# A change to a kernel

A Trainium2 kernel in Tile. Each change is traced through the code before it is run; then its result is given, and at the end why.

## The inputs

From the reference program:

~~~python
kernel_name = 'mk_decoder_preln_d1_seqx_r4_23ee3c'
~~~

The reference program's inputs, by name, type and shape:

~~~text
x: float32 [4, 512, 512]
ctx_512: float32 [4, 512, 128]
L0_attn_weight_qkv: float32 [3072, 512]
L0_attn_weight_proj: float32 [512, 2048]
L0_ffn_gate_w: float32 [8, 512]
L0_ffn_w1: float32 [8, 352, 512]
L0_ffn_w2: float32 [8, 352, 512]
L0_ffn_w3: float32 [8, 512, 352]
L0_ffn_sw1: float32 [704, 512]
L0_ffn_sw2: float32 [704, 512]
L0_ffn_sw3: float32 [512, 704]
~~~

## The kernel

This version passes the check below. Parts that the changes do not touch are left out, as marked.

~~~python
from contextlib import ExitStack
import concourse.bass as bass
import concourse.tile as tile
from concourse import mybir
from concourse.masks import make_causal_mask, make_identity
from concourse._compat import with_exitstack
F32 = mybir.dt.float32
BF16 = mybir.dt.bfloat16
AF = mybir.ActivationFunctionType
ALU = mybir.AluOpType
AX = mybir.AxisListType
PSUM = bass.MemoryType.PSUM
P = 128
B, S, HID = 4, 512, 512
NT = S // P
NC = HID // P
NKV, QPG, D = 4, 4, 128
XKV, XG, XD = 8, 4, 16
E, I = 8, 352
IS = 2 * I
NI = -(-IS // P)
TT = B * NT
NTILE = 36
PAIRS = E // 2
SINGLE = NTILE - PAIRS
I32 = mybir.dt.int32
IC = [(0, 128), (128, 128), (256, 96)]
EPS = 1e-5
MASK = -3.0e38
# ... lines 30 to 45 left out
):
    nc = tc.nc
    const = ctx.enter_context(tc.tile_pool(name="const", bufs=1))
    xpool = ctx.enter_context(tc.tile_pool(name="xpool", bufs=1))
    small = ctx.enter_context(tc.tile_pool(name="small", bufs=4))
    ident = const.tile([P, P], F32, tag="ident", name="ident")
    make_identity(nc, ident)
    masks = const.tile([P, NT, P], F32, tag="masks", name="masks")
    make_causal_mask(nc, masks[:, 0, :], mask_val=MASK)
    ones16 = const.tile([P, P], BF16, tag="ones16", name="ones16")
    nc.gpsimd.memset(ones16, 1.0)
    tri16 = const.tile([P, P], BF16, tag="tri16", name="tri16")
# ... lines 58 to 61 left out
        fill=0.0,
# ... lines 63 to 66 left out
    back = const.tile([P, TT], F32, tag="back", name="back")
# ... lines 68 to 74 left out
    rowsum = const.tile([P, TT], I32, tag="rowsum", name="rowsum")
    nc.gpsimd.iota(rowsum, pattern=[[0, B], [P // NT, NT]], base=0, channel_multiplier=1)
    rownum = const.tile([P, TT], F32, tag="rownum", name="rownum")
    mults = const.tile([P, TT], F32, tag="mults", name="mults")
# ... lines 79 to 85 left out
    tileno = const.tile([P, NTILE], F32, tag="tileno", name="tileno")
# ... lines 87 to 93 left out
    mhalf = const.tile([P, NT], F32, tag="mhalf", name="mhalf")
    nc.gpsimd.memset(mhalf, -0.5)
    before = const.tile([P, E, E], F32, tag="before", name="before")
# ... lines 97 to 101 left out
        fill=0.0,
# ... lines 103 to 106 left out
    pinned_mm, pinned = True, False
    class Ordered:
        def __init__(self, engine, always=False):
            self.engine, self.always = engine, always
        def __getattr__(self, name):
            def call(*args, **kw):
                i = getattr(self.engine, name)(*args, **kw)
                if self.always or pinned or pinned_mm and self is tensor:
                    tc.keep_in_program_order(i)
                return i
            return call
# ... lines 118 to 121 left out
    xb = [xpool.tile([P, NT, HID], F32, tag=f"x{b}", name=f"x{b}") for b in range(B)]
    def norm_parts(b, dst, vector, gpsimd, engine):
        mv = small.tile([P, NT, 2], F32, tag="mv", name=f"mv{b}")
        def moments(s):
            st = small.tile([P, 6], F32, tag="st", name=f"st{b}_{s}")
            vector.bn_stats(st, xb[b][:, s, :])
            vector.bn_aggr(mv[:, s, :], st)
        rstd = small.tile([P, NT], F32, tag="rstd", name=f"rstd{b}")
        def scale():
            vector.tensor_scalar(rstd, mv[:, :, 1], EPS, None, ALU.add)
            gpsimd.tensor_tensor(rstd, rstd, mhalf, ALU.pow)
        def apply(s):
            engine.tensor_scalar(
                dst(s),
                xb[b][:, s, :],
                mv[:, s, 0:1],
                rstd[:, s : s + 1],
                ALU.subtract,
                ALU.mult,
            )
# ... lines 142 to 146 left out
    QSCALE = float(1.0 / D**0.5)
    Q = 32
    CELL = [0, 4, 7, 9]
    def lay(s):
        r = Q * s
        return [(0, r, P - r)] + ([(P - r, 0, r)] if r else [])
    def more_masks():
        for s in range(1, NT):
            n = P - Q * s
            fixed_pool.tensor_copy(masks[:, s, :], masks[:, 0, :])
            fixed_pool.memset(masks[:n, s, n:], 0.0)
            for p in range(n, P, Q):
                fixed_pool.memset(masks[p : p + Q, s, :n], MASK)
    def rows_of_tiles():
        fixed.tensor_scalar(rowsum, rowsum, P - 1, None, ALU.bitwise_and)
        fixed.tensor_copy(rownum, rowsum)
    SIDE = [
# ... lines 164 to 170 left out
    fpool = ctx.enter_context(tc.tile_pool(name="ffn", bufs=1))
    dram = ctx.enter_context(tc.tile_pool(name="dram", bufs=1, space=bass.MemoryType.DRAM))
    normed = dram.tile([B * S + 1, HID], F32, tag="normed", name="normed")
    late_pj = ctx.enter_context(ExitStack())
    pj = late_pj.enter_context(tc.tile_pool(name="proj", bufs=1, side="right"))
    late_wp = ctx.enter_context(ExitStack())
    wp = late_wp.enter_context(tc.tile_pool(name="wattn", bufs=1))
    NB = 4
    cqTs, ckTs, vpad, ctxs = [], [], [], []
    cxn = cxnT = ctxT = rows0 = rows1 = None
    def heads(t):
        return t.rearrange("(h r) s -> h r s", r=32)
    def quarter(t, n):
        return t[:, n * P : (n + 1) * P]
    def five(tag, name, parts=(1,) * 5):
        t = wp.tile([P, 5 * S], F32, tag=tag, name=name)
        ends = [S * sum(parts[:k]) for k in range(len(parts) + 1)]
        return [t[:, i:j] for i, j in zip(ends, ends[1:])]
    def load_context(b, t):
        ctxs.append(t.rearrange("p (s d) -> p s d", s=NT))
        sync.dma_start(ctxs[b], cx[b].rearrange("(s p) d -> p s d", p=P))
    def turn_context(b, t):
        for s in range(NT):
            tensor.transpose(quarter(t, s), ctxs[b][:, s, :], ident)
        scalar.copy(ctxT, t)
    def turn_tokens(s, xn, t):
        for c in range(NC):
            tensor.transpose(quarter(t, c), xn[:, c * P : (c + 1) * P], ident)
        scalar.copy(
            cxnT[:, :, s * P : (s + 1) * P], t.rearrange("p (c d) -> p c d", c=NC)
        )
    def pad_values(b):
        gpsimd.tensor_copy(
            vpad[b % 2][:, :, :, 0:XD],
            ctxs[b].rearrange("p s (k d) -> p s k d", d=XD),
        )
    def prepare(n):
        b, kv = divmod(n, XKV)
        q, k = heads(cqTs[n % NB]), heads(ckTs[n % NB])
        r = (kv % 2) * 64
        if n >= NB:
            sync.dma_start(q[:, XD, :], rows0)
        for h in range(XG):
            sync.dma_start(
                q[h, 0:XD, :], cxnT[r + h * XD : r + (h + 1) * XD, kv // 2, :]
            )
            sync.dma_start(k[h, 0:XD, :], ctxT[kv * XD : (kv + 1) * XD, :])
    with ExitStack() as ph:
        p2 = ph.enter_context(tc.tile_pool(name="a2", bufs=2))
        ps = ph.enter_context(tc.tile_pool(name="aps", bufs=2, space=PSUM))
# ... lines 221 to 225 left out
        wv = wp.tile([P, NC, NKV, D], F32, tag="wv", name="wv")
        wqk, wpr = [], []
        for g in range(NKV):
            t = wp.tile([P, NC, (QPG + 1) * D], F32, tag=f"wqk{g}", name=f"wqk{g}")
# ... lines 230 to 237 left out
            t = pj.tile([P, QPG, HID], F32, tag=f"wpr{g}", name=f"wpr{g}")
# ... lines 239 to 251 left out
        xns, xnTs, vs, v4s, kTs, qTs, turned, outs = {}, {}, {}, {}, {}, {}, {}, {}
        def norm(b, name):
            xns[b] = []
            def inputs(s):
                xns[b].append(p2.tile([P, HID], F32, tag="xn", name=f"{name}_{s}"))
                return xns[b][s]
            return norm_parts(b % B, inputs, fixed, nc.gpsimd, fixed)
        def norm_first():
            xns[0], parts = [], []
            def moments(s):
                st = small.tile([P, 6], F32, tag="st", name=f"fst{s}")
                mv = small.tile([P, 2], F32, tag="fmv", name=f"fmv{s}")
                rstd = small.tile([P, 1], F32, tag="frstd", name=f"frstd{s}")
                vector.bn_stats(st, xb[0][:, s, :])
                vector.bn_aggr(mv, st)
                vector.tensor_scalar(rstd, mv[:, 1:2], EPS, None, ALU.add)
                fixed_pool.tensor_tensor(rstd, rstd, mhalf[:, 0:1], ALU.pow)
                parts.append((mv, rstd))
            def apply(s):
                mv, rstd = parts[s]
                xn = p2.tile([P, HID], F32, tag="xn", name=f"xn0_{s}")
                vector.tensor_scalar(
                    xn, xb[0][:, s, :], mv[:, 0:1], rstd, ALU.subtract, ALU.mult
                )
                xns[0].append(xn)
# ... lines 277 to 282 left out
        def turn(b, s):
            if s == 0:
                xnTs[b] = p2.tile([P, NC, S], F32, tag="xnT", name=f"xnT{b}", bufs=1)
            t = ps.tile([P, NC, P], F32, tag="mm", name=f"xt{b}_{s}")
            for c in range(NC):
                tensor.transpose(t[:, c, :], xns[b][s][:, c * P : (c + 1) * P], ident)
            nc.scalar.copy(xnTs[b][:, :, s * P : (s + 1) * P], t)
        def product(name, operands, done):
            held = []
            def job(k, lhsT, rhs):
                if k == 0:
                    held.append(ps.tile([P, S], F32, tag="mm", name=name))
                tensor.matmul(
                    held[0], lhsT=lhsT, rhs=rhs, start=k == 0, stop=k == len(operands) - 1
                )
                if k == len(operands) - 1:
                    done(held[0])
# ... lines 300 to 303 left out
        def values(b):
            jobs = []
            vs[b] = dram.tile([NKV, Q, S // Q, D], F32, tag=f"vs{b}", name=f"vs{b}")
            for s in range(NT):
                def done(t, s=s):
                    v = p2.tile([P, HID], F32, tag="xn", name=f"v{b}_{s}")
                    nc.scalar.copy(v, t)
                    for k in range(P // Q):
                        nc.sync.dma_start(
                            vs[b][:, :, s * (P // Q) + k, :].rearrange("g r d -> r g d"),
                            v[k * Q : (k + 1) * Q].rearrange("r (g d) -> r g d", g=NKV),
                        )
# ... lines 316 to 327 left out
        def spread(b, g):
            v4 = p2.tile([P, S // Q, D], F32, tag="v4", name=f"v4_{b}_{g}", bufs=1)
            for a in range(P // Q):
                nc.sync.dma_start(v4[a * Q : (a + 1) * Q], vs[b][g])
            v4s[b, g] = v4
        def project(b, g, h):
            def done(t):
                if h == QPG:
                    kT = p2.tile([P, S], F32, tag="kT", name=f"kT{b}_{g}")
                    nc.scalar.copy(kT, t)
                    kTs[b, g] = kT
                else:
                    qT = p2.tile([P, S], F32, tag="qT", name=f"qT{b}_{g}_{h}", bufs=3)
                    nc.scalar.mul(qT, t, QSCALE)
                    qTs[b, g, h] = qT
            return product(
                f"pq{b}_{g}_{h}",
                [(wqk[g][:, c, h * D : (h + 1) * D], xnTs[b][:, c, :]) for c in range(NC)],
                done,
            )
# ... lines 348 to 360 left out
        def scores(u):
            b, g, h = u
            qT, kT = qTs.pop(u), kTs[b, g]
            pr = [
                p2.tile(
# ... lines 366 to 373 left out
            nmx = small.tile([P, NT], F32, tag="nmx", name=f"nmx{b}_{g}_{h}")
            sm = small.tile([P, NT], F32, tag="sm", name=f"sm{b}_{g}_{h}")
            def part(i):
                n = (i + 1) * P
                sc = ps.tile([P, S], F32, tag="sc", name=f"sc{b}_{g}_{h}_{i}")
# ... lines 379 to 394 left out
            def divide():
                rs = small.tile([P, NT], F32, tag="rs", name=f"rs{b}_{g}_{h}")
                fixed.reciprocal(rs, sm)
                for i in range(NT):
                    fixed.tensor_scalar(pr[i], pr[i], rs[:, i : i + 1], None, ALU.mult)
            def turn_blocks():
                if h == 0:
                    turned[b, g] = p2.tile(
# ... lines 403 to 415 left out
        def bank_of(a, name):
            return ps.tile([P, QPG, NT, Q], F32, tag=f"po{a}", name=name, bufs=1)
        def attend(b, g):
# ... lines 419 to 443 left out
            o = pj.tile([P, QPG, S], F32, tag="oT", name=f"oT{b}_{g}", bufs=NKV)
# ... lines 445 to 455 left out
        idle = ps.tile([P, S], F32, tag="sc", name="idle")
        bank_of(0, "unused")
        def keep_busy(count):
            for _ in range(count):
                tensor.transpose(idle[:, 0:P], ident, ident)
        for s, count in enumerate((20, 8, 9, 4)):
# ... lines 462 to 468 left out
        for job in project(0, 0, QPG) + project(0, 0, 0):
            job()
        more_masks()
        waiting, ahead, norms = values(0), [], []
        def enter_tile(s):
            t = ps.tile([P, S], F32, tag="mm", name=f"tx0_{s}")
            if s < 0:
                turn_context(0, t)
            else:
                turn_tokens(s, xns[B][s], t)
        def claim_queries():
            nonlocal cqTs
            *cqTs, t = five("wqk0", "cq")
            load_context(0, t)
        def claim_keys():
            nonlocal ckTs, ctxT
            *ckTs, ctxT = five("wqk1", "ck")
        def claim_values():
            nonlocal rows0, rows1
            *some, t = five("wqk2", "cv", (2, 2, 1))
            vpad.extend(v.rearrange("p (s k d) -> p s k d", s=NT, k=XKV) for v in some)
            rows0, rows1 = t[0:XG], t[32 : 32 + XG]
            nc.gpsimd.memset(rows0, 0.0)
            nc.gpsimd.memset(rows1, 1.0)
            nc.sync.dma_start(normed[B * S : B * S + 1], rows0[0:1, :])
        def claim_tokens():
            nonlocal cxnT
            cxnT = wp.tile([P, NC, S], F32, tag="wv", name="cxnT")
        def clear(some, n):
            for t in some()[2 * n : 2 * n + 2]:
                nc.gpsimd.memset(t, 0.0)
        def clear_values(n):
            nc.gpsimd.memset(vpad[n], 0.0)
            nc.gpsimd.memset(vpad[n][:, :, :, XD : XD + 1], 1.0)
        def ones():
            for t in ckTs:
                nc.sync.dma_start(heads(t)[:, XD, :], rows1)
# ... lines 506 to 518 left out
        for _ in range(2):
            waiting.pop(0)()
        PRB = [2, 2, 1, 1]
        owed = len(waiting)
        LAST = (0, 1, 1, 2)
        later = []
        def quota(b, g, h):
            if b == 0:
                return ((5, 5, 4, 0) if g == 0 else (3, 5, 5, 3))[h]
            if b < B - 1 or g == 0:
                return ((3, 7, 6, 4) if g == 0 else (3, 6, 6, 4))[h]
            return NT if n == len(units) - 1 else LAST[h] + (n > len(units) - 6)
        for n, u in enumerate(units):
# ... lines 532 to 534 left out
            if b > 0 and (g, h) == (0, 0):
                begun = len(waiting) % NC
                waiting[begun:begun] = values(b)
                owed = begun + NT * NC
            if b == B - 1 and g * QPG + h > 10:
# ... lines 540 to 550 left out
            if whole:
                left = len(waiting) % NC
                count = left + (NC if left < 2 else 0) + 2
            some = waiting[:count]
            del waiting[: len(some)]
            owed -= len(some)
            early_turn = turns and not whole
            def fill(*lists):
                for jobs in lists:
                    if jobs:
                        jobs.pop(0)()
                        return
            for k in range(NT):
                between[k]()
                if turns:
                    turns.pop(0)()
                    if whole and k == 1:
                        norms.pop(0)()
                        norms.pop(0)()
                if k == 1:
                    for job in later:
                        job()
                if k == 0 and early_turn:
                    fill(some, ahead)
                elif not whole:
                    fill(ahead, some)
            later = [divide, turn_blocks]
            if n == 0:
                rows_of_tiles()
            if len(norms) > 2 or norms and b == B - 1 and g * QPG + h > 12:
                norms.pop(0)()
            if whole:
                ahead = project(b + 1, 0, QPG) + project(b + 1, 0, 0)
                while len(some) > 2:
                    fill(some)
            elif h == QPG - 1 and len(ahead) >= NC:
                for _ in range(max(1, len(some) - 2)):
                    fill(some)
            if h == 0 and n > 0:
                while ahead:
                    fill(ahead)
                fill(some)
                b_, g_, _ = units[n - 1]
                attend(b_, g_)
                waiting += output(b_, g_)
                if g > 0:
                    spread(b, g)
            while ahead or some:
                fill(ahead, some)
            if (g, h) == (0, 2):
                spread(b, 0)
            if b == B - 1:
                for job in early.get((g, h), []):
                    job()
        for job in later + waiting:
            job()
        prepare(0)
        attend(B - 1, NKV - 1)
        last_outs = [outs[B - 1, g] for g in range(NKV)]
    probs = fpool.tile([P, TT, E], F32, tag="probs", name="probs")
    ranks = fpool.tile([P, TT, E], F32, tag="ranks", name="ranks")
    COL = P // NC
    gate = fpool.tile([P, NC, COL], F32, tag="gate", name="gate")
    stack = fpool.tile([P, E], F32, tag="stack", name="stack")
    HALF = P // 2
    late_sh = ctx.enter_context(ExitStack())
    def open_shared():
        nonlocal sh, sw12, swl, sw3, hT
        sh = late_sh.enter_context(tc.tile_pool(name="shared", bufs=1, side="right"))
        sw12 = sh.tile([P, NC, 2, IS - HALF], F32, tag="sw12", name="sw12")
        swl = sh.tile([P, NC, 2, HALF], F32, tag="swl", name="swl")
        sw3 = sh.tile([P, NI, HID], F32, tag="sw3", name="sw3")
        hT = [sh.tile([P, S], F32, tag=f"hT{j}", name=f"shT{j}") for j in range(NI)]
        w12 = [w.rearrange("(c p) i -> p c i", p=P) for w in (sw1T, sw2T)]
        moves = []
        for j in range(NI - 1):
            cols = slice(j * P, (j + 1) * P)
            moves += [(sw12[:, :, k, cols], w12[k][:, :, cols]) for k in range(2)]
        moves += [(swl[:, :, k, :], w12[k][:, :, IS - HALF :]) for k in range(2)]
        moves += [(sw3[:, j, :], sw3T[j * P : (j + 1) * P]) for j in range(NI - 1)]
        moves.append((sw3[HALF:, NI - 1, :], sw3T[IS - HALF :]))
        return [lambda to=to, of=of: sync.dma_start(to, of) for to, of in moves]
    sh = sw12 = swl = sw3 = hT = None
    fnTs = {}
    soon = []
    def group(jobs, bank, name, operands, done):
        held = []
        for k, (lhsT, rhs) in enumerate(operands):
            def job(k=k, lhsT=lhsT, rhs=rhs):
                if k == 0:
                    held.append(bank(name))
                tensor.matmul(
                    held[0], lhsT=lhsT, rhs=rhs, start=k == 0, stop=k == len(operands) - 1
                )
                if k == len(operands) - 1:
                    done(held[0])
            jobs.append(job)
    def add_to(b, s, store=False):
        def add(t):
            xs = xb[b][:, s, :]
            vector.tensor_tensor(xs, t, xs, ALU.add)
            if store:
                for p, r, n in lay(s):
                    sync.dma_start(out[b, s * P + r : s * P + r + n, :], xs[p : p + n])
        return add
    def shared_jobs(b, bank):
        jobs = []
        fn = fnTs[b]
        for j in range(NI - 1):
            sl = []
            def gate_(t, j=j, sl=sl):
                sl.append(sh.tile([P, S], F32, tag="sl", name=f"sl{b}_{j}", bufs=2))
                scalar.activation(sl[0], t, AF.Tanh, scale=0.5)
                vector.scalar_tensor_tensor(sl[0], sl[0], 1.0, t, ALU.add, ALU.mult)
            def mul(t, j=j, sl=sl):
                vector.scalar_tensor_tensor(hT[j], t, 0.5, sl[0], ALU.mult, ALU.mult)
            for k, done in enumerate((gate_, mul)):
                group(
                    jobs,
                    bank,
                    f"sh{b}_{j}_{k}",
                    [
                        (sw12[:, c, k, j * P : (j + 1) * P], fn[:, c, :])
                        for c in range(NC)
                    ],
                    done,
                )
        def both(t):
            sl = sh.tile([P, S], F32, tag="sl", name=f"sl{b}_l", bufs=2)
            scalar.activation(sl[:HALF], t[:HALF], AF.Tanh, scale=0.5)
            vector.scalar_tensor_tensor(
                sl[HALF:], sl[:HALF], 1.0, t[:HALF], ALU.add, ALU.mult
            )
            soon.append(
                lambda: vector.scalar_tensor_tensor(
                    hT[NI - 1][HALF:], t[HALF:], 0.5, sl[HALF:], ALU.mult, ALU.mult
                )
            )
        group(
            jobs,
            bank,
            f"sh{b}_l",
            [(swl[:, c].rearrange("p k i -> p (k i)"), fn[:, c, :]) for c in range(NC)],
            both,
        )
        for s in range(NT):
            cols = slice(s * P, (s + 1) * P)
            group(
                jobs,
                bank,
                f"sy{b}_{s}",
                [(hT[j][:, cols], sw3[:, j, :]) for j in range(NI - 1)]
                + [(hT[NI - 1][HALF:, cols], sw3[HALF:, NI - 1, :])],
                add_to(b, s, True),
            )
        return jobs
    with ExitStack() as ph:
        p1 = ph.enter_context(tc.tile_pool(name="c1", bufs=1))
        p2 = ph.enter_context(tc.tile_pool(name="c2", bufs=2))
        ps = ph.enter_context(tc.tile_pool(name="cps", bufs=1, space=PSUM))
        NU = B * XKV
        xn, *more = five("wqk3", "cxn", (4, 1))
        xn = xn.rearrange("p (s d) -> p s d", s=NT)
        for b in range(2, B):
            more.append(p1.tile([P, S], F32, tag=f"ctx{b}", name=f"ctx{b}"))
# ... lines 716 to 724 left out
        def single(name):
            return ps.tile([P, S], F32, tag="s1", name=name, bufs=3)
        def enter(b):
            parts = norm_parts(b, lambda s: xn[:, s, :], vector, gpsimd, gpsimd)
            apply = parts[NT + 1 :]
            parts[NT + 1 :] = [lambda: [job() for job in apply]]
            return parts + [lambda: pad_values(b)], [
                lambda: turn_context(b, single(f"tc{b}"))
            ] + [
                lambda s=s: turn_tokens(s, xn[:, s, :], single(f"tx{b}_{s}"))
                for s in range(NT)
            ]
        nmxs = {}
        def row_maxima(n, step, mm, tag="s1"):
            q, k = cqTs[n % NB], ckTs[n % NB]
            s, gp = divmod(step, 2)
            if step == 0:
                nmxs[n] = p2.tile([P, NT, XG], F32, tag="nmx", name=f"cnmx{n}")
            scs = [
                ps.tile([P, S], F32, tag=tag, name=f"s1_{n}_{step}_{i}", bufs=3)
                for i in range(2)
            ]
            for i in range(2):
                r = 32 * (2 * gp + i)
                mm.append(
                    lambda i=i, r=r: tensor.matmul(
                        scs[i],
                        lhsT=q[r : r + 32, s * P : (s + 1) * P],
                        rhs=k[r : r + 32, :],
                        start=True,
                        stop=True,
                    )
                )
            def reduce():
                for i in range(2):
                    h = 2 * gp + i
                    vector.tensor_reduce(
                        nmxs[n][:, s, h : h + 1], scs[i], AX.X, ALU.max, negate=True
                    )
            return reduce
        def shift(n):
            t = single(f"tm{n}")
            tensor.transpose(
                t[: NT * XG, 0:P], nmxs.pop(n).rearrange("p s h -> p (s h)"), ident
            )
            m = p2.tile([NT * XG, P], F32, tag="m", name=f"cm{n}")
            vector.tensor_copy(m, t[: NT * XG, 0:P])
            q = heads(cqTs[n % NB])
            for s in range(NT):
                sync.dma_start(
                    q[:, XD, s * P : (s + 1) * P], m[s * XG : (s + 1) * XG, :]
                )
        def weights(n, step, mm, tag="s2"):
            q, k = cqTs[n % NB], ckTs[n % NB]
            t, gp = step // 2, 1 - step % 2
            scs = [
                ps.tile([P, S], F32, tag=tag, name=f"s2_{n}_{step}_{i}", bufs=3)
                for i in range(2)
            ]
            ws = [
                p2.tile([P, S], F32, tag="w", name=f"w{n}_{step}_{i}", bufs=10)
                for i in range(2)
            ]
            for i in range(2):
                r = 32 * (2 * gp + i)
                mm.append(
                    lambda i=i, r=r: tensor.matmul(
                        scs[i],
                        lhsT=k[r : r + 32, t * P : (t + 1) * P],
                        rhs=q[r : r + 32, :],
                        start=True,
                        stop=True,
                    )
                )
            def exps():
                for i in range(2):
                    scalar.activation(ws[i], scs[i], AF.Exp, scale=1.0 / XD**0.5)
            return ws, exps
        def gather(n, po, ws, t):
            b, kv = divmod(n, XKV)
            for h in range(XG):
                tensor.matmul(
                    po[32 * h : 32 * (h + 1), :],
                    lhsT=vpad[b % 2][:, t, kv, :],
                    rhs=ws[h],
                    start=t == 0,
                    stop=t == NT - 1,
                )
        def take(n, po):
            oT = p2.tile([P, S], F32, tag="oT", name=f"coT{n}")
            scalar.copy(oT, po)
            return oT
        def add_heads(n, oT):
            b, kv = divmod(n, XKV)
            t = single(f"to{n}")
            for s in range(NT):
                tensor.transpose(quarter(t, s), oT[:, s * P : (s + 1) * P], ident)
            t = t.rearrange("p (s g d) -> p s g d", s=NT, d=32)
            rs = p2.tile([P, NT, XG], F32, tag="rs", name=f"crs{n}")
            vector.reciprocal(rs, t[:, :, :, XD])
            o = p2.tile([P, NT, XG, XD], F32, tag="o", name=f"co{n}")
# ... lines 826 to 833 left out
        def route(b):
            parts = norm_parts(
                b, lambda s: xn[:, s, :], vector, gpsimd, vector if b == B - 1 else gpsimd
            )
            apply = parts[NT + 1 :]
            parts[NT + 1 :] = [lambda: [job() for job in apply]]
            def tokens(s):
                if s == 0:
                    fnTs[b] = sh.tile([P, NC, S], F32, tag="fnT", name=f"fnT{b}")
# ... lines 843 to 855 left out
        def logits(b, bank, then):
            held = []
            def chunks():
                t = bank(f"lc{b}")
                for c in range(NC):
                    tensor.matmul(
                        t[c * COL : (c + 1) * COL, :],
                        lhsT=gate[:, c, :],
                        rhs=fnTs[b][:, c, :],
                        start=True,
                        stop=True,
                    )
                held.append(p1.tile([P, S], F32, tag="lc", name=f"lcs{b}"))
                scalar.copy(held[0], t)
            def sums():
                t = bank(f"lg{b}")[:, 0 : NT * E].rearrange("p (s e) -> p s e", e=E)
                for s in range(NT):
                    tensor.matmul(
                        t[:, s, :],
                        lhsT=held[0][:, s * P : (s + 1) * P],
                        rhs=stack,
                        start=True,
                        stop=True,
                    )
                then(t)
            return [chunks, lambda: None, sums, lambda: None]
        def choose(b, lg):
            full = [P, NT, E, E]
            mx = small.tile([P, NT], F32, tag="gmx", name=f"gmx{b}")
            pb = p1.tile([P, NT, E], F32, tag="pb", name=f"pb{b}", bufs=2)
            gt = p1.tile(full, F32, tag="gt", name=f"gt{b}")
            ge = p1.tile(full, F32, tag="ge", name=f"ge{b}")
            mine = pb.unsqueeze(3).to_broadcast(full)
            theirs = pb.unsqueeze(2).to_broadcast(full)
            these = slice(b * NT, (b + 1) * NT)
            def exp():
                vector.tensor_reduce(mx, lg, AX.X, ALU.max)
                vector.tensor_tensor(
                    pb, lg, mx.unsqueeze(2).to_broadcast([P, NT, E]), ALU.subtract
                )
                scalar.activation(pb, pb, AF.Exp)
            def divide():
                vector.tensor_reduce(mx, pb, AX.X, ALU.add)
                vector.reciprocal(mx, mx)
                vector.tensor_tensor(
                    pb, pb, mx.unsqueeze(2).to_broadcast([P, NT, E]), ALU.mult
                )
                vector.tensor_copy(probs[:, these, :], pb)
            def compare():
                vector.tensor_tensor(gt, theirs, mine, ALU.is_gt)
                vector.tensor_tensor(ge, theirs, mine, ALU.is_ge)
            def count():
                vector.tensor_tensor(
                    ge, ge, before.unsqueeze(1).to_broadcast(full), ALU.mult
                )
                vector.tensor_tensor(gt, gt, ge, ALU.max)
                vector.tensor_reduce(ranks[:, these, :], gt, AX.X, ALU.add)
            exp()
            return [divide, compare, count]
        LAG = 14
        SWAP = 8 * XKV + 24
        spare = ["fill", "s2", "s2", "s2"]
        def bank(name):
            tag = "fill" if busy else spare[0]
            spare.append(spare.pop(0))
            return ps.tile([P, S], F32, tag=tag, name=name, bufs=3 if tag == "s2" else 1)
        jobs, fill, po, last, oT = [], [], None, None, None
        for s in range(NT):
            group(
                fill,
                bank,
                f"pl{s}",
                [
                    (last_outs[g][h][:, s * P : (s + 1) * P], wpr[g][:, h, :])
                    for g in range(0 if s > 0 else NKV - 1, NKV)
                    for h in range(QPG)
                ],
                add_to(B - 1, s),
            )
        def run(some, count):
            for job in some[:count]:
                if job is not None:
                    job()
            del some[:count]
        busy = True
        moments, turn = [], []
        pinned = True
        def catch_up():
            run(soon, len(soon))
        def finish(pair):
            gather(*pair)
            return (pair[0], take(*pair[:2])) if pair[3] == NT - 1 else None
        for i in range(0, LAG, 2):
            n, step = divmod(i, 8)
            mm = []
            after = [row_maxima(n, step + k, mm, f"s{k + 1}") for k in range(2)]
            run(mm, 4)
            run(after, 2)
            run(fill, 2)
            if n > 0 and step == 0:
                shift(n - 1)
            if step == 2:
                prepare(n + 1)
        for i in range(LAG, NU * 8):
            n, step = divmod(i, 8)
            m, mstep = divmod(i - LAG, 8)
            whole = step % 2 == 0
            if i == SWAP:
                run(fill, len(fill))
                late_pj.close()
                loads = open_shared()
            mm1, mm2 = [], []
            ws, exps = weights(m, mstep, mm2)
            reduce = row_maxima(n, step, mm1)
            for j in range(2):
                mm2[j]()
                mm1[j]()
            exps()
            reduce()
            catch_up()
            if whole:
                run(fill, -(-2 * len(fill) // (SWAP - i)) if i < SWAP else 2)
            elif last is not None:
                oT = finish(last) or oT
            if step == 0:
                shift(n - 1)
            if n < NU - 1 and step == 3:
                prepare(n + 1)
            b, u = divmod(n, XKV)
            if b < B - 1:
                if u == XKV - 3 and step == 0:
                    moments, turn = enter(b + 1)
                if u >= XKV - 3 and moments:
                    run(moments, 1)
                if whole and (u == XKV - 2 and step > 3 or u == XKV - 1):
                    run(turn, 1 if u == XKV - 2 or step == 0 else 2)
            if mstep == 0:
                nextpo = ps.tile([P, S], F32, tag="po", name=f"cpo{m}")
            if whole:
                held = ws
            else:
                po = nextpo
                last = (m, po, ws + held, mstep // 2)
            if oT is not None and mstep == 4:
                add_heads(*oT)
                if oT[0] % XKV == XKV - 1:
                    b = oT[0] // XKV
                    parts, tokens = route(b)
                    jobs += [None] + parts + [None] * (2 if b > 0 else 1)
                    for job in tokens:
                        jobs += [(job,)] + [None] * (b > 0)
                    def more(b=b):
                        fill.extend(logits(b, bank, lambda lg: jobs.extend(choose(b, lg))))
                        fill.extend(shared_jobs(b, bank))
                    jobs.append(more)
                oT = None
            if jobs and not isinstance(jobs[0], tuple):
                run(jobs, 1)
            elif jobs and whole:
                jobs.pop(0)[0]()
            if i > SWAP:
                run(loads, 1)
        for i in range(NU * 8 - LAG, NU * 8, 2):
            m, mstep = divmod(i, 8)
            mm = []
            ws, exps = zip(*[weights(m, mstep + k, mm, f"s{2 - k}") for k in range(2)])
            run(mm, 4)
            run(list(exps), 2)
            catch_up()
            run(fill, 2)
            if i == NU * 8 - LAG:
                shift(NU - 1)
            oT = finish(last) or oT
            if mstep == 0:
                po = ps.tile([P, S], F32, tag="po", name=f"cpo{m}")
            last = (m, po, ws[1] + ws[0], mstep // 2)
            if mstep == 2:
                add_heads(*oT)
                oT = None
            run(jobs, 2)
        run(fill, 4)
        oT = finish(last)
        busy = False
        run(fill, 4)
        add_heads(*oT)
        run(jobs, len(jobs))
        parts, tokens = route(B - 1)
        run(parts, len(parts))
        while len(fill) > 20:
            run(fill, 1)
            catch_up()
        chosen = []
        parts = logits(B - 1, single, lambda lg: chosen.extend(choose(B - 1, lg)))
        for s in range(NT):
            tokens[s]()
            run(fill, 3)
        chunks, _, sums, _ = parts
        chunks()
        run(fill, 4)
        sums()
        run(chosen, len(chosen))
        run(fill, len(fill))
        pinned = pinned_mm = False
    late_wp.close()
    wall = ctx.enter_context(tc.tile_pool(name="wall", bufs=1))
    w1all = wall.tile([P, E, NC, I], F32, tag="w1all", name="w1all")
    w2all = wall.tile([P, E, NC, I], F32, tag="w2all", name="w2all")
    slots, gains = [], []
    with ExitStack() as ph:
        ps = ph.enter_context(tc.tile_pool(name="dps", bufs=1, space=PSUM))
        pd = ph.enter_context(ExitStack())
        p2 = pd.enter_context(tc.tile_pool(name="d2", bufs=1))
        jobs = shared_jobs(
            B - 1, lambda name: ps.tile([P, S], F32, tag="fill", name=name, bufs=4)
        )
        EARLY = 2 * NC
        for job in jobs[:EARLY]:
            job()
        sel = p2.tile([P, TT, E], BF16, tag="sel", name="sel")
        nc.vector.tensor_scalar(sel, ranks, 1.5, None, ALU.is_lt)
        column = p2.tile([P, P], F32, tag="column", name="column")
# ... lines 1077 to 1083 left out
        pos = ps.tile([P, TT, E], F32, tag="pos", name="pos")
# ... lines 1085 to 1093 left out
        tot = ps.tile([P, E], F32, tag="tot", name="tot")
# ... lines 1095 to 1098 left out
        full = p2.tile([P, E, TT], F32, tag="full", name="full")
# ... lines 1100 to 1107 left out
        ntile = p2.tile([P, E], F32, tag="ntile", name="ntile")
        nc.vector.tensor_reduce(ntile, full, AX.X, ALU.add)
        ahead = p2.tile([P, E, E], F32, tag="ahead", name="ahead")
# ... lines 1111 to 1113 left out
        first = p2.tile([P, E], F32, tag="first", name="first")
        nc.vector.tensor_reduce(first, ahead, AX.X, ALU.add)
        end = p2.tile([P, E], F32, tag="end", name="end")
        nc.vector.tensor_tensor(end, first, ntile, ALU.add)
        behind = p2.tile([P, E], F32, tag="behind", name="behind")
        nc.vector.tensor_scalar(behind, ntile, float(P), None, ALU.mult)
        half = p2.tile([P, E], F32, tag="half", name="half")
# ... lines 1121 to 1124 left out
        nth = p2.tile([P, E], F32, tag="nth", name="nth")
        nc.vector.tensor_reduce(nth, ahead, AX.X, ALU.add)
        shift = p2.tile([P, E], F32, tag="shift", name="shift")
# ... lines 1128 to 1132 left out
        last = back[:, TT - E :]
# ... lines 1134 to 1144 left out
        its = p2.tile([P, E], F32, tag="its", name="its")
        nc.vector.tensor_reduce(its, ahead, AX.X, ALU.add)
        past = p2.tile([P, NTILE, E], F32, tag="past", name="past")
# ... lines 1148 to 1153 left out
        whose = p2.tile([P, NTILE], F32, tag="whose", name="whose")
        nc.vector.tensor_reduce(whose, past, AX.X, ALU.add)
        owner = fpool.tile([P, SINGLE], I32, tag="owner", name="owner")
# ... lines 1157 to 1165 left out
        owners = fpool.tile([P, E], I32, tag="owners", name="owners")
        nc.vector.tensor_scalar(owners, its, float(E - 1), None, ALU.min)
        rare = fpool.tile([P, 1], I32, tag="rare", name="rare")
        nc.vector.tensor_tensor(rare, its[:, 0:1], its[:, 1:2], ALU.min)
        nc.vector.tensor_scalar(first, first, float(P), None, ALU.mult)
        slot = p2.tile([P, TT, E], F32, tag="slot", name="slot")
# ... lines 1172 to 1174 left out
        over = p2.tile([P, TT, E], F32, tag="over", name="over")
# ... lines 1176 to 1182 left out
        for k in range(2):
            mine = p2.tile([P, TT, E], F32, tag="mine", name=f"mine{k}")
# ... lines 1185 to 1187 left out
            at = p2.tile([P, TT], F32, tag="at", name=f"at{k}")
            nc.vector.tensor_reduce(at, mine, AX.X, ALU.add)
            t = fpool.tile([P, TT], I32, tag=f"slots{k}", name=f"slots{k}")
# ... lines 1191 to 1195 left out
            t = fpool.tile([P, TT], F32, tag=f"gains{k}", name=f"gains{k}")
# ... lines 1197 to 1199 left out
        both = p2.tile([P, TT2], I32, tag="both", name="both")
# ... lines 1201 to 1203 left out
        for op, value in ((ALU.bitwise_and, P - 1), (ALU.arith_shift_right, 7)):
            i = p2.tile([P, TT2], I32, tag=f"i{value}", name=f"i{value}")
            nc.vector.tensor_scalar(i, both, value, None, op)
            f = p2.tile([P, TT2], F32, tag=f"f{value}", name=f"f{value}")
# ... lines 1208 to 1210 left out
        pick = ps.tile([P, 5, NTILE], F32, tag="pick", name="pick")
        for k in range(2):
            half = slice(k * TT, (k + 1) * TT)
            at_place = p2.tile([P, TT, P], BF16, tag="at_place", name=f"at_place{k}")
            in_tile = p2.tile([P, TT, NTILE], BF16, tag="in_tile", name=f"in_tile{k}")
            nums = p2.tile([P, TT, 5, NTILE], BF16, tag="nums", name=f"nums{k}")
# ... lines 1217 to 1241 left out
            for i in range(3):
                g = p2.tile([P, TT], BF16, tag=f"g{i}", name=f"g{k}_{i}")
# ... lines 1244 to 1250 left out
                if i < 2:
                    left = p2.tile([P, TT], F32, tag=f"left{i}", name=f"left{k}_{i}")
# ... lines 1253 to 1262 left out
        own = p2.tile([P, NTILE], F32, tag="own", name="own")
        nc.vector.tensor_scalar(own, pick[:, 0], float(B * S), None, ALU.add)
        picked = fpool.tile([P, NTILE], I32, tag="picked", name="picked")
        nc.vector.scalar_tensor_tensor(picked, pick[:, 1], float(P), own, ALU.mult, ALU.add)
        by_half = []
        for k in range(2):
            t = fpool.tile([P, PAIRS], I32, tag=f"half{k}", name=f"half{k}")
            nc.vector.tensor_copy(t, picked[:, SINGLE:])
            nc.vector.memset(t[(1 - k) * P // 2 : (2 - k) * P // 2], B * S)
            by_half.append(t)
        gain = fpool.tile([P, NTILE], F32, tag="gain", name="gain")
        nc.vector.tensor_copy(gain, pick[:, 2])
# ... lines 1275 to 1277 left out
        rx = ctx.enter_context(tc.tile_pool(name="rx", bufs=2))
# ... lines 1279 to 1282 left out
        def gather_rows(t):
            xg = rx.tile([P, HID], F32, tag="xg", name=f"xg{t}", bufs=4)
            nc.gpsimd.indirect_dma_start(
                out=xg,
                out_offset=None,
                in_=normed,
                in_offset=bass.IndirectOffsetOnAxis(ap=picked[:, t : t + 1], axis=0),
            )
            xgs[t] = xg
        def turn_rows(t, ps, bufs=2):
            xT = rx.tile([P, NC, P], F32, tag="xT", name=f"xT{t}")
            bank = ps.tile([P, NC, P], F32, tag="t", name=f"xt{t}", bufs=bufs)
            for c in range(NC):
                tensor.transpose(bank[:, c, :], xgs[t][:, c * P : (c + 1) * P], ident)
            nc.scalar.copy(xT, bank)
            xTs[t] = xT
        for job in jobs[EARLY:-12]:
            job()
            run(soon, len(soon))
        for t in range(3):
            gather_rows(t)
        for t in range(2):
            turn_rows(t, ps, 1)
        for job in jobs[-12:]:
            job()
    late_sh.close()
    rows = out.rearrange("b s d -> (b s) d")
    with ExitStack() as ph:
        wl = ph.enter_context(tc.tile_pool(name="wall3", bufs=1, side="right"))
        p2 = ph.enter_context(tc.tile_pool(name="r2", bufs=2))
        ps = ph.enter_context(tc.tile_pool(name="rps", bufs=2, space=PSUM))
        w3all = wl.tile([P, E, len(IC), HID], F32, tag="w3all", name="w3all")
# ... lines 1315 to 1319 left out
        def owners_of(t):
            if t < SINGLE:
                return number_of(owner[0:1, t : t + 1])
            k = 2 * (t - SINGLE)
            return number_of(owners[0:1, k : k + 1])
        second = {}
        def copy_second(t):
            k = 2 * (t - SINGLE) + 1
            e = number_of(owners[0:1, k : k + 1], mybir.EngineType.DVE)
            for w, to in (
                (w1all, xb[0][:, :, 0:I]),
                (w2all, xb[1][:, :, 0:I]),
                (w3all, xb[2][:, 0 : len(IC), :]),
            ):
                if w is w3all:
                    nc.vector.tensor_copy(to[:, 0:2, :], w[:, e, 0:2, :])
                    nc.vector.tensor_copy(to[: I - 256, 2, :], w[: I - 256, e, 2, :])
                else:
                    nc.vector.tensor_copy(to, w[:, e, :, :])
                second[t, id(w)] = to
        def number_of(where, engine=mybir.EngineType.PE):
            loads, (e,) = nc.values_load_multi_w_load_instructions(
                where,
                engines=[engine],
                min_val=0,
                max_val=E - 1,
                skip_runtime_bounds_check_because="a count of at most E - 1 by its minimum",
                bass_reorder=False,
            )
            for i in loads:
                tc.keep_in_program_order(i)
            return e
        def parts_of(t, e, w):
            if t < SINGLE:
                return [(slice(0, P), w[:, e])]
            return [(slice(0, P // 2), w[:, e]), (slice(P // 2, P), second[t, id(w)])]
        def project(t, e, w, tag):
            h = ps.tile([P, I], F32, tag=tag, name=f"{tag}_{t}")
            for c in range(NC):
                for some, of in parts_of(t, e, w):
                    tensor.matmul(
                        h[some],
                        lhsT=xTs[t][:, c, some],
                        rhs=of[:, c, :],
                        start=c == 0,
                        stop=c == NC - 1,
                    )
            return h
        def turn_hidden(t, hm):
            ht = ps.tile([P, len(IC), P], F32, tag="ht", name=f"ht{t}", bufs=1)
            for ic, (i0, m) in enumerate(IC):
                tensor.transpose(ht[:m, ic, :], hm[:, i0 : i0 + m], ident)
            hT = p2.tile([P, len(IC), P], F32, tag="hT", name=f"hT{t}")
            nc.vector.tensor_copy(hT[:, 0:2, :], ht[:, 0:2, :])
            nc.vector.tensor_copy(hT[: I - 256, 2, :], ht[: I - 256, 2, :])
            return hT
        def leave(t, e, hT):
            y = ps.tile([P, HID], F32, tag="y", name=f"y{t}", bufs=1)
            parts = parts_of(t, e, w3all)
            for ic, (_, m) in enumerate(IC):
                for some, of in parts:
                    tensor.matmul(
                        y[some],
                        lhsT=hT[:m, ic, some],
                        rhs=of[:m, ic, :],
                        start=ic == 0,
                        stop=ic == len(IC) - 1,
                    )
            yo = p2.tile([P, HID], F32, tag="yo", name=f"yo{t}")
            nc.scalar.activation(yo, y, AF.Copy, scale=gain[:, t : t + 1])
            for to in (
                [picked[:, t : t + 1]]
                if t < SINGLE
                else [half[:, t - SINGLE : t - SINGLE + 1] for half in by_half]
            ):
                nc.gpsimd.indirect_dma_start(
                    out=rows,
                    out_offset=bass.IndirectOffsetOnAxis(ap=to, axis=0),
                    in_=yo,
                    in_offset=None,
                    bounds_check=B * S - 1,
                    oob_is_err=False,
                    compute_op=ALU.add,
                )
        BEHIND = 4
        _, (w,) = nc.values_load_multi_w_load_instructions(
            rare[0:1, 0:1],
            engines=[
                mybir.EngineType.PE,
                mybir.EngineType.Activation,
                mybir.EngineType.DVE,
                mybir.EngineType.Pool,
                mybir.EngineType.SP,
            ],
            min_val=0,
            max_val=E,
            skip_runtime_bounds_check_because="a count of at most E",
        )
        pinned_mm = True
        late = []
        order = list(range(SINGLE))
        for k in range(1, PAIRS):
            order.insert(3 + 7 * k, SINGLE + k)
        for n, t in enumerate(order):
            if n + 3 < len(order):
                gather_rows(order[n + 3])
            if n + 2 < len(order) and order[n + 2] > SINGLE:
                copy_second(order[n + 2])
            e = owners_of(t)
            h1 = project(t, e, w1all, "h1")
            sl = p2.tile([P, I], F32, tag="sl", name=f"sl{t}")
            nc.scalar.activation(sl, h1, AF.Silu)
            count = 0 if n < BEHIND else 2 if len(late) > 1 and n % 4 == 0 and n > 8 else 1
            now, late = late[:count], late[count:]
            turned = [(u, o, turn_hidden(u, hm)) for u, o, hm in now[:1]]
            if 1 < n + 1 < len(order):
                turn_rows(order[n + 1], ps)
            h2 = project(t, e, w2all, "h2")
            hm = p2.tile([P, I], F32, tag="hm", name=f"hm{t}", bufs=BEHIND + 2)
            nc.vector.tensor_tensor(hm, h2, sl, ALU.mult)
            late.append((t, e, hm))
            turned += [(u, o, turn_hidden(u, hm)) for u, o, hm in now[1:]]
            for some in turned:
                leave(*some)
        for u, o, hm in late:
            leave(u, o, turn_hidden(u, hm))
        pinned_mm = False
        with tc.If(w < E):
            t = SINGLE
# ... lines 1449 to 1453 left out
            sl = p2.tile([P, I], F32, tag="sl", name=f"sl{t}")
            nc.scalar.activation(sl, h1, AF.Silu)
            h2 = project(t, e, w2all, "h2")
            hm = p2.tile([P, I], F32, tag="hm", name=f"hm{t}", bufs=BEHIND + 2)
            nc.vector.tensor_tensor(hm, h2, sl, ALU.mult)
            leave(t, e, turn_hidden(t, hm))
def kernel(
    x,
# ... lines 1462 to 1471 left out
):
# ... lines 1473 to 1487 left out
    }
    nc = bacc.Bacc("TRN2", target_bir_lowering=False, num_devices=1)
    arrays, args = {}, []
    for name, a in laid.items():
        a = np.ascontiguousarray(a)
        arrays[f"in_{name}"] = a
        args.append(
            nc.dram_tensor(
                f"in_{name}", a.shape, mybir.dt.from_np(a.dtype), kind="ExternalInput"
            ).ap()
        )
    args.append(nc.dram_tensor("out_0", (B, S, HID), F32, kind="ExternalOutput").ap())
# ... lines 1500 to 1504 left out
~~~

## The check

Each version is built for the chip and then run in the instruction-level simulator with its race detector on. The run must end, and the outputs must be finite and agree with the reference within bounds. A version can fail by a data race, a semaphore race, a deadlock, NaN or inf, wrong values, a read of memory that it has not written, or a refusal by the build. The simulator fills memory that was never written with NaN and refuses most reads of bytes that still belong to an earlier tile. Tile gives a tile its slot at its first write; tiles of one tag take their slots in the order in which the code first writes them, while other ready work may be reordered; a deadlock over slots is found when the kernel is built.

## Change 1, to the kernel above

~~~diff
--- before.py
+++ after.py
@@ -633,18 +633,41 @@
     sh = sw12 = swl = sw3 = hT = None
     fnTs = {}
     soon = []
+    class Job:
+        def __init__(self, name, k, lhsT, rhs, last, held, bank, done):
+            self.name, self.k, self.lhsT, self.rhs, self.last = name, k, lhsT, rhs, last
+            self.held, self.bank, self.done, self.begun = held, bank, done, False
+            self.halves = {0, 1} if lhsT.shape[0] == P else {1}
+        def multiply(self, rows, stop):
+            if self.k == 0 and not self.begun:
+                run_soon()
+                self.held.append(self.bank(self.name))
+            whole = self.lhsT.shape[0] == P
+            tensor.matmul(
+                self.held[0],
+                lhsT=self.lhsT[rows] if whole else self.lhsT,
+                rhs=self.rhs[rows] if whole else self.rhs,
+                start=self.k == 0 and not self.begun,
+                stop=self.last and stop,
+            )
+            self.begun = True
+        def half(self, n):
+            if n in self.halves:
+                self.halves.remove(n)
+                self.multiply(slice(n * HALF, (n + 1) * HALF), not self.halves)
+        def finish(self):
+            if self.last:
+                self.done(self.held[0])
+        def __call__(self):
+            self.multiply(slice(0, P), True)
+            self.finish()
+    def run_soon():
+        while soon:
+            soon.pop(0)()
     def group(jobs, bank, name, operands, done):
         held = []
         for k, (lhsT, rhs) in enumerate(operands):
-            def job(k=k, lhsT=lhsT, rhs=rhs):
-                if k == 0:
-                    held.append(bank(name))
-                tensor.matmul(
-                    held[0], lhsT=lhsT, rhs=rhs, start=k == 0, stop=k == len(operands) - 1
-                )
-                if k == len(operands) - 1:
-                    done(held[0])
-            jobs.append(job)
+            jobs.append(Job(name, k, lhsT, rhs, k == len(operands) - 1, held, bank, done))
     def add_to(b, s, store=False):
         def add(t):
             xs = xb[b][:, s, :]
@@ -755,13 +778,12 @@
                         stop=True,
                     )
                 )
-            def reduce():
-                for i in range(2):
-                    h = 2 * gp + i
-                    vector.tensor_reduce(
-                        nmxs[n][:, s, h : h + 1], scs[i], AX.X, ALU.max, negate=True
-                    )
-            return reduce
+            def reduce(i):
+                h = 2 * gp + i
+                vector.tensor_reduce(
+                    nmxs[n][:, s, h : h + 1], scs[i], AX.X, ALU.max, negate=True
+                )
+            return [lambda i=i: reduce(i) for i in range(2)]
         def shift(n):
             t = single(f"tm{n}")
             tensor.transpose(
@@ -945,12 +967,13 @@
         def finish(pair):
             gather(*pair)
             return (pair[0], take(*pair[:2])) if pair[3] == NT - 1 else None
+        resting = False
         for i in range(0, LAG, 2):
             n, step = divmod(i, 8)
             mm = []
             after = [row_maxima(n, step + k, mm, f"s{k + 1}") for k in range(2)]
             run(mm, 4)
-            run(after, 2)
+            run(after[0] + after[1], 4)
             run(fill, 2)
             if n > 0 and step == 0:
                 shift(n - 1)
@@ -967,15 +990,28 @@
             mm1, mm2 = [], []
             ws, exps = weights(m, mstep, mm2)
             reduce = row_maxima(n, step, mm1)
-            for j in range(2):
-                mm2[j]()
-                mm1[j]()
-            exps()
-            reduce()
-            catch_up()
-            if whole:
-                run(fill, -(-2 * len(fill) // (SWAP - i)) if i < SWAP else 2)
-            elif last is not None:
+            if fill and isinstance(fill[0], Job) and not resting:
+                filler = fill.pop(0)
+                for mm, n_ in ((mm2, step % 2), (mm1, 1 - step % 2)):
+                    run(mm, 2)
+                    filler.half(n_)
+                exps()
+                reduce[0]()
+                filler.finish()
+                reduce[1]()
+                resting = filler.last
+                catch_up()
+            else:
+                for j in range(2):
+                    mm2[j]()
+                    mm1[j]()
+                exps()
+                run(reduce, 2)
+                catch_up()
+                resting = False
+                if whole and fill and not isinstance(fill[0], Job):
+                    run(fill, 2)
+            if not whole and last is not None:
                 oT = finish(last) or oT
             if step == 0:
                 shift(n - 1)
~~~

### Trace

1. The diff, hunk by hunk.
- Hunk 1: `class Job` replaces the closures of `group`. A Job can issue its matmul as two K=64 halves into `held[0]`. `run_soon` drains `soon` before a group's first write.
- Hunk 2: `row_maxima` returns a list of two single reduces into `nmxs[n]`.
- Hunk 3: the prologue runs `after[0] + after[1]`, and `resting = False` is added.
- Hunk 4: in the main loop one Job per trip goes in halves, behind mm2 and behind mm1, with one trip of rest after each group's last Job. The old pace was two fill jobs on each even trip, or the SWAP formula. Tags touched: `fill` (one buffer while `busy`), `s1`, `s2`, and indirectly `fnT`, `sl`, `hT`.

2. Are the flags right when a Job is split? On odd trips half 1 goes first with `start=self.k == 0 and not self.begun`, so True for k=0. The other half has `begun` True, so start=False. Stop is `self.last and stop`, with stop = `not self.halves`, True only on the second half. A 64-row operand (`hT[NI - 1][HALF:, cols]`) has halves {1}, so `half(0)` does nothing and `half(1)` uses it unsliced. Start and stop come out once each per group.

3. Can two row tiles write one bank at the same time? The Trainium skill's PSUM page warns of different row tiles in one bank. Even trip: mm2 has gp=1 (rows 64, 96), then half 0 (rows 0-63), then mm1 with gp=0 (rows 0, 32), then half 1. `mm1[0]` needs rows 0-31, which half 0 is streaming through, and matmuls start in program order, so half 1 starts behind both. Odd trip: mm2 is on rows 0 and 32, then half 1, then mm1 on 64 and 96, then half 0. The next trip's filler starts with the half that ended this trip. Both orders put a matmul on the earlier half's row groups in between. No overlap is shown.

4. Do the reduces keep their readers and writers? Prologue: four lambdas, `run(..., 4)`. Main loop: `reduce[0]` and `reduce[1]`, or `run(reduce, 2)`. All columns h = 2*gp + i are written before `shift`. The loop variable `mm` in the new branch is only an alias; the tail sets `mm = []` again. Closed.

5. Deferred reads of `fill`: `both` appends to `soon` inside `filler.finish()`, and `catch_up()` follows in the same trip, before any new bank. Closed.

6. Is the early fill drained by SWAP = 88? It starts with 4 + 3*16 = 52 jobs; seven prologue trips take 14, leaving 38. One per trip plus a few rests from i=14 ends near i=55. Closed.

7. How does the new pace fit `shared_jobs`? Per batch: 10 groups of 4, one of 4, four of 6, so 68 Jobs in 15 groups. With rests that is 83 trips, plus the logits entries on even trips. A batch of the loop lasts 64 trips. The old pace was 72 entries in 72 trips. The question is whether a buffer relies on that pace. `fnTs[b] = sh.tile([P, NC, S], F32, tag="fnT", ...)` comes from a pool with `bufs=1`, so all batches share one slot, and the first 44 Jobs of each batch read `fn[:, c, :]`.

8. Batch 0. m=7 ends at i=77, `finish` gives oT at i=79, and `mstep == 4` at i=82. `jobs` gets None, six parts (four moments, scale, joined apply), None: trips 82-89. Tokens go at 90, 92, 94, 96 and `more` at 97. Logits run at 98 and 100. The first Job is at 101. Ten groups at five trips fill 101-150; `sh0_l` is 151-154. The sy groups are 156-161, 163-168, 170-175, 177-182, with a rest at 183. Loads: 18 moves at 89-106, each ahead of its Job (sw12 by 98, swl by 100, sw3 by 106).

9. Batch 1. Route is at 146: None, six parts, two Nones occupy 146-154, and token 0 writes fnT1 at 156. The last reader of fnT0 was issued at 154, so this hand-over holds by two trips. `more` is at 164, but fill still holds batch 0 until 182. Logits 1 run at 184 and 186. Jobs start at 187: ten groups are 187-236, `sh1_l` 237-240. The last reads of fnT1 are therefore coded at i=240.

10. Batch 2. Route is at 210: nine entries 210-218, token 0 at i=220. The choose entries of batch 1 (added at 186) are long gone and do not delay it. So fnT2 is taken at 220, while readers of fnT1 are coded in trips 222-240. At the old pace: batch 0 ends at 168, logits 170 and 172, Jobs from 174, the 44th at 216, before 220. The old code met the bound; the new one misses it by 20 trips.

11. Could scheduling rescue it? The lines of `tokens` are partly left out; the tile with its tag at `s == 0` is printed, and its writes must precede `more`, whose Jobs read it. `pinned = True` holds the wrapped engines in program order. The first write of fnT2 waits for every reader of fnT1. If it is on ScalarE, the exps of i=221 on stand behind it; `s2` has three banks at two per trip, so TensorE soon stops at `weights`, before the fnT1 Jobs. If it is on VectorE, the `s1` reduces stop likewise. Either way the readers of fnT1 wait for work behind the write that waits for them: a cycle.

12. Ranking. Flags, row tiles, loads and deferred reads close. The cycle on `fnT` follows from fixed trip counts, not timing, and appears when slots are assigned in the build. The forecast is a deadlock over the single `fnT` slot at i=220.

Verdict before the run: it deadlocks (chance of passing: 6 in 100).

### Result

The version deadlocked.

~~~text
DeadlockException: Deadlock detected!
Tile fnT2_10128 (needed by I-10134, InstTensorCopy from kernel.py::113) is waiting for a slot of tag 'fnT' of pool 'shared' (bufs=1); all of that tag's slots are held by fnT1_8591.
Tile s2_26_0_1_10154 (needed by I-10160, InstMatmult from kernel.py::113) is waiting for a slot of tag 's2' of pool 'cps' (bufs=3); all of that tag's slots are held by s2_25_7_0_10135, s2_25_7_1_10136, s2_26_0_0_10153.
If the tiles on a line above must be live at the same time, raise bufs= for their tag or give some of them another tag.
  line 1536, in kernel: with tile.TileContext(nc) as tc:
~~~

## Trying a fix

Step 10 found it, step 11 the stall: fnT2_10128 waits while fnT1_8591 holds the slot, and s2_26_0_1_10154 is coded two trips later. Alternate batches need separate slots; placing the even ones in `p1` keeps the one-Job pace and adds nothing to the crowded later phase.

~~~diff
--- before.py
+++ after.py
@@ -862,5 +862,7 @@
             def tokens(s):
                 if s == 0:
-                    fnTs[b] = sh.tile([P, NC, S], F32, tag="fnT", name=f"fnT{b}")
+                    fnTs[b] = (sh if b % 2 else p1).tile(
+                        [P, NC, S], F32, tag="fnT", name=f"fnT{b}"
+                    )
                 t = single(f"tf{b}_{s}")
                 for c in range(NC):
~~~

`fnT2` now follows `fnT0`, last read at 154, and `fnT3` follows `fnT1` after the loop. `sums` of batch 2 is the fifteenth entry left and still precedes `run(jobs, len(jobs))`. `p1` grows by 8192 bytes per partition while `proj` is open; printed tiles suggest about 200 KB of roughly 213 KB, but left-out tiles could change that. A race hidden by the deadlock remains the other risk. Chance of passing: 77 in 100.

The patched version failed with a data race.

~~~text
PsumBankConflict: PSUM bank conflict (core 0): PE WRITE(pl1_5248) and the earlier PE WRITE(pl1_5248) both use PSUM bank 6, partitions 0-31, and nothing orders them: the earlier instruction is PE instruction #1948 and engine PE is only synchronized with PE instructions through #1942. PSUM collision: two Tensor Engine matmuls from different row tiles (stationary operands at SBUF partitions 0 and 64, tiling mode 64x128) write the same PSUM bank quadrant (partitions 0-127 and 0-127) without ordering. The PE array runs different row tiles of one tiling mode concurrently; on trn2 this is NRT error 1004 (PSUM_COLLISION) at 4 or more fp32 columns per matmul and silently wrong sums at 1-2 columns. Order the two with a semaphore wait, or put them on different banks. (neuron-cc's scheduler fences such pairs, in a pass concourse does not run; Tile serializes the accesses to each PSUM bank.)
[cut]
~~~

### A second try, on top of the first

The run got past the `fnT` deadlock; another fault, which it hid, now shows. Two PE writes of pl1_5248 meet in bank 6: K=64 halves at SBUF partitions 0 and 64, mode 64x128. The earlier is #1948, yet PE is synchronized only through #1942. `multiply` slices `lhsT[rows]` and `rhs[rows]`, so each Job puts two row tiles in `held[0]`; score matmuls between them give queue order, not completion, contrary to step 3. All eight banks are taken (`fill` 1, `s1` 3, `s2` 3, `po` 1), so no second bank exists. A repair must keep both halves on one row tile. Halving the columns of `lhsT` gives K=128, M=64 writes to partitions 0-63 and 64-127, as `project` already does; each half then needs its own start and stop.

~~~diff
--- before.py
+++ after.py
@@ -639,15 +639,14 @@
             self.held, self.bank, self.done, self.begun = held, bank, done, False
             self.halves = {0, 1} if lhsT.shape[0] == P else {1}
-        def multiply(self, rows, stop):
+        def multiply(self, cols):
             if self.k == 0 and not self.begun:
                 run_soon()
                 self.held.append(self.bank(self.name))
-            whole = self.lhsT.shape[0] == P
             tensor.matmul(
-                self.held[0],
-                lhsT=self.lhsT[rows] if whole else self.lhsT,
-                rhs=self.rhs[rows] if whole else self.rhs,
-                start=self.k == 0 and not self.begun,
-                stop=self.last and stop,
+                self.held[0][cols],
+                lhsT=self.lhsT[:, cols],
+                rhs=self.rhs,
+                start=self.k == 0,
+                stop=self.last,
             )
             self.begun = True
@@ -655,10 +654,11 @@
             if n in self.halves:
                 self.halves.remove(n)
-                self.multiply(slice(n * HALF, (n + 1) * HALF), not self.halves)
+                whole = self.lhsT.shape[0] < P
+                self.multiply(slice(0, P) if whole else slice(n * HALF, (n + 1) * HALF))
         def finish(self):
             if self.last:
                 self.done(self.held[0])
         def __call__(self):
-            self.multiply(slice(0, P), True)
+            self.multiply(slice(0, P))
             self.finish()
     def run_soon():
~~~

Both halves use all 128 rows, hence one row tile, and write disjoint quadrants, so the collision goes and neither start clears the other's bits. Every printed `lhsT` has 128 columns. The 64-row operand stays one matmul, following K=128 writes as in the passing kernel. The cut message may have listed another fault, and mixing M=64 with K=32 score matmuls brings new tile modes; both seem smaller risks than the benefit of the `project` precedent. Chance of passing: 82 in 100.

The patched version passed the check.

The run confirms both edits together, in the simulator and not on a chip. The patch cures both faults, gives up the K=64 row halves, and shows no further place to mend. The first edit was run alone and got past the deadlock; the second was not run without the first. Corrections: "each Job puts two row tiles" fails for 64-row and unsplit Jobs; "Every printed `lhsT`" holds for the Jobs only, since `gate[:, c, :]` has 32 columns. "A repair must keep both halves on one row tile" is too strict: a completion wait between the row halves would also order them, as the message says. The space total guessed at left-out tiles.

## Why change 1 failed

A single slot passes on only after its last reader, and pinned engines cannot bring a reader forward past work that waits. The first half comes from the message and the `bufs=1` pool, the trip numbers from the code. Before the change the 44th reader of `fnT1` came at 216, ahead of the request for `fnT2` at 220; with the change it comes at 240.

The second rule: two TensorE writes from different row tiles of one tiling mode into the same bank and quadrant need a completion wait or an explicit drain between them. It is in the second message and on the Trainium skill's PSUM page. Queue order is not enough, and score matmuls between the halves add no wait. Before the change the fillers kept this rule because each K=128 product was one matmul over all rows. Column halves keep one row tile; different column tiles may write disjoint partitions of one bank together.

On a chip. The build stops while the instructions are being ordered, so no program exists and nothing reaches a chip.

The trace in hindsight. The forecast was right, and step 10 decided it. Step 11 left the copying engine open because `tokens` is partly left out; the stuck tag is `s2` and not `s1`, which likely settles it for ScalarE. The trace did not isolate the idle trips as decisive: without them the 44 readers would run from 173 to 216, before 220 (not run). Step 3 proves false as a closure. It found matmuls between the halves and took their queue order for protection, and the first try's run met the collision there. Step 12 repeats the error where it counts row tiles among the points that close. The build of the original change stopped before any simulation, so this fault stayed hidden. The patched version passed, but it no longer splits rows, so it does not bear out step 3.

To carry over. When a change alters how fast queued jobs drain, recount for each later batch the trip of the last reader of every single-buffered tile against the trip in which the next batch first writes it, idle trips included. When it splits a matmul by rows, look for a completion wait or an explicit drain between the halves that share a bank and quadrant, since queue order does not separate row tiles.
